# A change to a kernel

A Trainium2 kernel in Tile for eight cores. Each change is traced through the code before it is run; then its result is given, and at the end why.

## The inputs

From the reference program:

~~~python
kernel_name = 'mk_adj_preln_d2_adj_r2_ec9bae'
~~~

The reference program's inputs, by name, type and shape, before any split over the cores:

~~~text
x: bfloat16 [32, 256, 512]
adj: bfloat16 [32, 256, 256]
L0_gnn_router_w: bfloat16 [512, 4]
L0_gnn_router_b: bfloat16 [4]
L0_gnn_expert_w: bfloat16 [4, 512, 512]
L0_gnn_bn_gamma: bfloat16 [4, 512]
L0_gnn_bn_beta: bfloat16 [4, 512]
L1_gnn_Wq: bfloat16 [512, 512]
L1_gnn_Wk: bfloat16 [512, 512]
L1_gnn_Wv: bfloat16 [512, 512]
L1_gnn_Wo: bfloat16 [512, 512]
~~~

## The kernel

This version passes the check below.

~~~python
from concourse import mybir, bass
from concourse.masks import make_identity
from concourse.libnrt import (PhysicalAddress, get_dma_mask_from_physical,
                              logical_to_physical_core_id)
dt = mybir.dt
AF = mybir.ActivationFunctionType
ALU = mybir.AluOpType
AX = mybir.AxisListType
bf, f32, i32 = dt.bfloat16, dt.float32, dt.int32
GROUPS = [list(range(8))]
B = 4
SCALE = 512.0 ** -0.5
SHIFT = 20.0
def input_shard_spec():
    s = ("core_a", "core_b", "hbm")
    return {"x": (s, None, None), "adj": (s, None, None)}
def kernel(tc, ins, outs):
    nc = tc.nc
    x, adj = ins["x"], ins["adj"]
    out = outs[0]
    V, S, G, T = nc.vector, nc.scalar, nc.gpsimd, nc.tensor
    with tc.sbuf_pool(name="sb", bufs=1) as sb, tc.sbuf_pool(name="wk", bufs=2) as wk, \
            tc.psum_pool(name="ps", bufs=2) as ps:
        def psS():
            return ps.tile([128, 2, 512], f32, name="psS", tag="S", bufs=2)
        def psM(name="psM"):
            return ps.tile([128, 512], f32, name=name, tag="M", bufs=2)
        def psO():
            return ps.tile([128, 2, 4, 33], f32, name="psO", tag="O", bufs=2)
        S.preload_act_table_set("natural_log_exp_and_others")
        xn = [sb.tile([128, 2, 512], bf, name=f"xn{b}", tag=f"xn{b}") for b in range(B)]
        adjT = [sb.tile([128, 2, 256], bf, name=f"adjT{b}") for b in range(B)]
        W = sb.tile([128, 4 * 4 * 512], bf, name="W")
        xT = [sb.tile([128, 4, 256], bf, name=f"xT{b}") for b in range(B)]
        for b in range(B):
            nc.sync.dma_start(out=xn[b][:], in_=x[b].rearrange("(t p) d -> p t d", p=128))
        for b in range(B):
            nc.sync.dma_start_transpose(out=adjT[b][:], in_=adj[b])
        rw = sb.tile([128, 4, 4], bf, name="rw")
        G.dma_start(out=rw[:], in_=ins["L0_gnn_router_w"][:, :].rearrange("(k p) e -> p k e", p=128))
        rb = sb.tile([128, 4], bf, name="rb")
        G.dma_start(out=rb[:], in_=ins["L0_gnn_router_b"][:].unsqueeze(0).to_broadcast([128, 4]))
        gb = sb.tile([32, 128], bf, name="gb")
        G.dma_start(out=gb[0:16, :], in_=ins["L0_gnn_bn_gamma"][:, :].rearrange("e (k p) -> (e k) p", p=128))
        G.dma_start(out=gb[16:32, :], in_=ins["L0_gnn_bn_beta"][:, :].rearrange("e (k p) -> (e k) p", p=128))
        for e in range(4):
            S.dma_start(out=W[:, e * 2048:(e + 1) * 2048].rearrange("p (k d) -> p k d", k=4),
                        in_=ins["L0_gnn_expert_w"][e].rearrange("(k p) d -> p k d", p=128))
        for b in range(B):
            nc.sync.dma_start_transpose(out=xT[b][:], in_=x[b])
        wT = {}
        for n in ("Wq", "Wk", "Wv", "Wo"):
            wT[n] = sb.tile([128, 4, 512], bf, name=n)
            nc.sync.dma_start_transpose(out=wT[n][:], in_=ins["L1_gnn_" + n][:, :])
        ident = sb.tile([128, 128], bf, name="ident")
        make_identity(nc, ident[:])
        ones_m = sb.tile([128, 128], bf, name="ones_m")
        V.memset(ones_m[:], 1.0 / 512.0)
        ones_f = sb.tile([128, 128], f32, name="ones_f")
        V.memset(ones_f[:], 1.0)
        ones_c = sb.tile([128, 1], bf, name="ones_c")
        V.memset(ones_c[:], 1.0)
        eps = sb.tile([128, 1], f32, name="eps")
        V.memset(eps[:], 1e-5)
        shift = sb.tile([128, 1], f32, name="shift")
        V.memset(shift[:], -SHIFT)
        desc = sb.tile([128, 4], f32, name="desc")
        for e in range(4):
            V.memset(desc[:, e:e + 1], float(4 - e))
        Vg = [sb.tile([128, 2, 16, 33], bf, name=f"Vg{b}") for b in range(B)]
        for b in range(B):
            G.memset(Vg[b][:, :, :, 32:33], 1.0)
        h = [sb.tile([128, 2, 512], bf, name=f"h{b}", tag=f"h{b}") for b in range(B)]
        for b in range(B):
            st = wk.tile([128, 2, 6], f32, name="st1")
            mv = wk.tile([128, 2, 2], f32, name="mv1")
            rs = wk.tile([128, 2], f32, name="rs1")
            nb = wk.tile([128, 2], f32, name="nb1")
            for t in range(2):
                V.bn_stats(st[:, t, :], xn[b][:, t, :])
                V.bn_aggr(mv[:, t, :], st[:, t, :])
            S.activation(rs[:], mv[:, :, 1], AF.Ln, bias=eps[:])
            S.activation(rs[:], rs[:], AF.Exp, scale=-0.5)
            V.scalar_tensor_tensor(nb[:], mv[:, :, 0], -1.0, rs[:], op0=ALU.mult, op1=ALU.mult)
            for t in range(2):
                S.activation(h[b][:, t, :], xn[b][:, t, :], AF.Relu, scale=rs[:, t:t + 1], bias=nb[:, t:t + 1])
        Gt = [sb.tile([128, 4, 256], bf, name=f"Gt{b}", tag=f"Gt{b}") for b in range(B)]
        hs_ps = psM("hs_ps")
        for b in range(B):
            for k in range(4):
                for m in range(2):
                    T.matmul(hs_ps[:, b * 4 + k:b * 4 + k + 1], lhsT=h[b][:, m, k * 128:(k + 1) * 128],
                             rhs=ones_c[:], start=(m == 0), stop=(m == 1))
            g_ps = psS()
            for k in range(4):
                for m in range(2):
                    T.matmul(g_ps[:, k // 2, (k % 2) * 256:(k % 2) * 256 + 256],
                             lhsT=h[b][:, m, k * 128:(k + 1) * 128], rhs=adjT[b][:, m, :],
                             start=(m == 0), stop=(m == 1))
            for j in range(2):
                eng = V.tensor_copy if j == 0 else S.copy
                eng(Gt[b][:, 2 * j:2 * j + 2, :].rearrange("p a n -> p (a n)"), g_ps[:, j, :])
        hs = sb.tile([128, 4, 4], f32, name="hs")
        V.tensor_copy(hs[:].rearrange("p b k -> p (b k)"), hs_ps[:, 0:16])
        pr = sb.tile([128, 4, 4, 4], f32, name="pr")
        V.tensor_tensor(pr[:], hs[:].unsqueeze(2).to_broadcast([128, 4, 4, 4]),
                        rw[:].rearrange("p k e -> p e k").unsqueeze(1).to_broadcast([128, 4, 4, 4]), ALU.mult)
        prs = sb.tile([128, 16], f32, name="prs")
        V.tensor_reduce(prs[:].rearrange("p (b e) -> p b e", b=4), pr[:], axis=AX.X, op=ALU.add)
        sc_ps = psM("sc_ps")
        T.matmul(sc_ps[:, 0:16], lhsT=ones_f[:], rhs=prs[:], start=True, stop=True)
        sc = sb.tile([128, 4, 4], f32, name="sc")
        V.scalar_tensor_tensor(sc[:], sc_ps[:, 0:16].rearrange("p (b e) -> p b e", b=4), 1.0 / 256.0,
                               rb[:].unsqueeze(1).to_broadcast([128, 4, 4]), op0=ALU.mult, op1=ALU.add)
        mx = sb.tile([128, 4], f32, name="mx")
        V.tensor_reduce(mx[:], sc[:], axis=AX.X, op=ALU.max)
        eq = sb.tile([128, 4, 4], f32, name="eq")
        V.tensor_tensor(eq[:], sc[:], mx[:].unsqueeze(2).to_broadcast([128, 4, 4]), ALU.is_ge)
        V.tensor_tensor(eq[:], eq[:], desc[:].unsqueeze(1).to_broadcast([128, 4, 4]), ALU.mult)
        m2 = sb.tile([128, 4], f32, name="m2")
        V.tensor_reduce(m2[:], eq[:], axis=AX.X, op=ALU.max)
        idx = sb.tile([128, 4], i32, name="idx")
        V.tensor_scalar(idx[:], m2[:], -2048.0, 4.0 * 2048.0, op0=ALU.mult, op1=ALU.add)
        oh = sb.tile([128, 4, 4], f32, name="oh")
        V.tensor_tensor(oh[:], eq[:], m2[:].unsqueeze(2).to_broadcast([128, 4, 4]), ALU.is_equal)
        gt_ps = ps.tile([128, 32], bf, name="gt_ps", tag="M", bufs=2)
        T.transpose(gt_ps[:], gb[:], ident[0:32, 0:32])
        gbT = sb.tile([128, 32], f32, name="gbT")
        V.tensor_copy(gbT[:], gt_ps[:])
        outT = [sb.tile([128, 4, 256], bf, name=f"outT{b}", tag=f"xn{b}") for b in range(B)]
        st2 = sb.tile([128, B, 4, 6], f32, name="st2")
        for b in range(B):
            off = T.value_load(idx[0:1, b:b + 1], min_val=0, max_val=3 * 2048)
            o_ps = psS()
            for j in range(4):
                for k in range(4):
                    T.matmul(o_ps[:, j // 2, (j % 2) * 256:(j % 2) * 256 + 256],
                             lhsT=W[:, bass.ds(off + (k * 512 + j * 128), 128)], rhs=Gt[b][:, k, :],
                             start=(k == 0), stop=(k == 3))
            for j in range(4):
                V.bn_stats(st2[:, b, j, :], o_ps[:, j // 2, (j % 2) * 256:(j % 2) * 256 + 256])
            for j in range(2):
                S.copy(outT[b][:, 2 * j:2 * j + 2, :].rearrange("p a n -> p (a n)"), o_ps[:, j, :])
        ss = sb.tile([128, B, 2, 4], f32, name="ss")
        tmp = sb.tile([128, B, 4, 2], f32, name="tmp")
        me = st2[:].rearrange("p b j (s c) -> p (b j) s c", c=3)
        tmp_v = tmp[:].rearrange("p b j s -> p (b j) s")
        V.tensor_tensor(tmp_v, me[:, :, :, 1], me[:, :, :, 1], ALU.mult)
        V.scalar_tensor_tensor(tmp_v, tmp_v, 128.0, me[:, :, :, 2], op0=ALU.mult, op1=ALU.add)
        V.tensor_tensor(ss[:, :, 1, :], tmp[:, :, :, 0], tmp[:, :, :, 1], ALU.add)
        V.tensor_tensor(ss[:, :, 0, :], st2[:, :, :, 1], st2[:, :, :, 4], ALU.add)
        V.tensor_scalar(ss[:, :, 0, :], ss[:, :, 0, :], 128.0, None, op0=ALU.mult)
        con = sb.tile([128, 4, 8, 4], f32, name="con")
        for e in range(4):
            V.tensor_tensor(con[:, e], ss[:].rearrange("p b s j -> p (s j) b"),
                            oh[:, :, e].unsqueeze(1).to_broadcast([128, 8, 4]), ALU.mult)
        pay = sb.tile([128, 36], f32, name="pay")
        V.tensor_reduce(pay[:, 0:32], con[:].rearrange("p e s b -> p (e s) b"), axis=AX.X, op=ALU.add)
        V.tensor_reduce(pay[:, 32:36], oh[:].rearrange("p b e -> p e b"), axis=AX.X, op=ALU.add)
        allp = sb.tile([128, 8, 36], f32, name="allp")
        with tc.collective(replica_groups=GROUPS, shared_outs=[allp[:]], sems=1) as cc:
            inc = cc.remote_dma_broadcast_einops(allp[:], pay[:], remote_sem=cc.sems[0],
                                                 repeat="R p f -> S p R f")
            cc.wait_inc(cc.sems[0], inc, acquire=[allp[:]])
        tot = sb.tile([128, 36], f32, name="tot")
        V.tensor_reduce(tot[:], allp[:].rearrange("p r f -> p f r"), axis=AX.X, op=ALU.add)
        cnt = sb.tile([128, 4], f32, name="cnt")
        V.tensor_scalar(cnt[:], tot[:, 32:36], 256.0, 1.0, op0=ALU.mult, op1=ALU.max)
        V.reciprocal(cnt[:], cnt[:])
        mom = sb.tile([128, 4, 8], f32, name="mom")
        V.tensor_tensor(mom[:], tot[:, 0:32].rearrange("p (e s) -> p e s", e=4),
                        cnt[:].unsqueeze(2).to_broadcast([128, 4, 8]), ALU.mult)
        var = sb.tile([128, 4, 4], f32, name="var")
        V.tensor_tensor(var[:], mom[:, :, 0:4], mom[:, :, 0:4], ALU.mult)
        V.tensor_tensor(var[:], mom[:, :, 4:8], var[:], ALU.subtract)
        V.tensor_scalar(var[:], var[:], 1e-5, 1e-30, op0=ALU.add, op1=ALU.max)
        S.activation(var[:], var[:], AF.Ln)
        S.activation(var[:], var[:], AF.Exp, scale=-0.5)
        AB = sb.tile([128, 4, 8], f32, name="AB")
        V.tensor_tensor(AB[:, :, 0:4], var[:], gbT[:, 0:16].rearrange("p (e k) -> p e k", e=4), ALU.mult)
        t3 = sb.tile([128, 4, 4], f32, name="t3")
        V.tensor_tensor(t3[:], mom[:, :, 0:4], AB[:, :, 0:4], ALU.mult)
        V.tensor_tensor(AB[:, :, 4:8], gbT[:, 16:32].rearrange("p (e k) -> p e k", e=4), t3[:], ALU.subtract)
        sel = sb.tile([128, B, 8, 4], f32, name="sel")
        for b in range(B):
            V.tensor_tensor(sel[:, b], AB[:].rearrange("p e s -> p s e"),
                            oh[:, b, :].unsqueeze(1).to_broadcast([128, 8, 4]), ALU.mult)
        abb = sb.tile([128, B, 8], f32, name="abb")
        V.tensor_reduce(abb[:].rearrange("p b s -> p (b s)"), sel[:].rearrange("p b s e -> p (b s) e"),
                        axis=AX.X, op=ALU.add)
        eb = [sb.tile([128, 512], bf, name=f"eb{b}") for b in range(B)]
        for b in range(B):
            S.activation(eb[b][:], adjT[b][:].rearrange("p m n -> p (m n)"), AF.Exp, scale=2.0)
        recv = [sb.tile([128, 8, 1024], bf, name=f"recv{b}") for b in range(B)]
        def store(b):
            cc.wait_inc(cc.sems[b], incs[b], acquire=[recv[b][:]])
            for r in range(8):
                nc.sync.dma_start(out=out[4 * r + b].rearrange("(t p) d -> p t d", p=128),
                                  in_=recv[b][:, r].rearrange("p (t d) -> p t d", t=2))
        incs = {}
        with tc.collective(replica_groups=GROUPS, shared_outs=[r[:] for r in recv], sems=B) as cc:
            for b in range(B):
                x1T = sb.tile([128, 4, 256], bf, name=f"x1T{b}", tag=f"Gt{b}")
                for j in range(4):
                    V.tensor_scalar(x1T[:, j, :], outT[b][:, j, :], abb[:, b, j:j + 1], abb[:, b, 4 + j:5 + j],
                                    op0=ALU.mult, op1=ALU.add)
                V.tensor_scalar(x1T[:], x1T[:], 0.0, None, op0=ALU.max)
                V.tensor_tensor(x1T[:], x1T[:], xT[b][:], ALU.add)
                ln_ps = psM("ln_ps")
                for k in range(4):
                    T.matmul(ln_ps[:, 0:256], lhsT=ones_m[:], rhs=x1T[:, k, :], start=(k == 0), stop=(k == 3))
                xc = wk.tile([128, 4, 256], bf, name="xc")
                V.tensor_tensor(xc[:], x1T[:], ln_ps[:, 0:256].unsqueeze(1).to_broadcast([128, 4, 256]),
                                ALU.subtract)
                sq = wk.tile([128, 4, 256], bf, name="sq")
                S.activation(sq[:], xc[:], AF.Square)
                va_ps = psM("va_ps")
                for k in range(4):
                    T.matmul(va_ps[:, 0:256], lhsT=ones_m[:], rhs=sq[:, k, :], start=(k == 0), stop=(k == 3))
                rl = wk.tile([128, 256], f32, name="rl")
                S.activation(rl[:], va_ps[:, 0:256], AF.Ln, bias=eps[:])
                rb2 = wk.tile([128, 256], bf, name="rb2")
                S.activation(rb2[:], rl[:], AF.Exp, scale=-0.5)
                V.tensor_scalar(xc[:], xc[:], 0.0, None, op0=ALU.max)
                h2 = wk.tile([128, 4, 256], bf, name="h2")
                V.tensor_tensor(h2[:], xc[:], rb2[:].unsqueeze(1).to_broadcast([128, 4, 256]), ALU.mult)
                qT = wk.tile([128, 4, 256], bf, name="qT")
                kT = wk.tile([128, 4, 256], bf, name="kT")
                for d2 in range(2):
                    for dst, wn in ((qT, "Wq"), (kT, "Wk")):
                        p = psM("qk_ps")
                        for d in range(2):
                            for k in range(4):
                                T.matmul(p[:, d * 256:d * 256 + 256],
                                         lhsT=wT[wn][:, k, (2 * d2 + d) * 128:(2 * d2 + d + 1) * 128],
                                         rhs=h2[:, k, :], start=(k == 0), stop=(k == 3))
                        V.tensor_copy(dst[:, 2 * d2:2 * d2 + 2, :].rearrange("p a n -> p (a n)"), p[:])
                for m in range(2):
                    p = psM("v_ps")
                    for k in range(4):
                        T.matmul(p[:], lhsT=h2[:, k, m * 128:(m + 1) * 128], rhs=wT["Wv"][:, k, :],
                                 start=(k == 0), stop=(k == 3))
                    S.copy(Vg[b][:, m, :, 0:32], p[:].rearrange("p (h d) -> p h d", h=16))
                on = wk.tile([128, 2, 512], bf, name="on")
                for g in range(4):
                    op = psO()
                    for pr_ in range(2):
                        sp = psS()
                        for hh in range(2):
                            r0 = 32 * (2 * pr_ + hh)
                            for m in range(2):
                                T.matmul(sp[:, hh, m * 256:(m + 1) * 256],
                                         lhsT=kT[r0:r0 + 32, g, m * 128:(m + 1) * 128],
                                         rhs=qT[r0:r0 + 32, g, :], start=True, stop=True)
                        pt = wk.tile([128, 2, 512], bf, name="pt", bufs=4)
                        S.activation(pt[:], sp[:], AF.Exp, scale=SCALE, bias=shift[:])
                        p2 = wk.tile([128, 2, 512], bf, name="p2", bufs=4)
                        eng = G if (pr_ == 1 and g % 2 == 1) else V
                        eng.tensor_tensor(p2[:], pt[:], eb[b][:].unsqueeze(1).to_broadcast([128, 2, 512]), ALU.mult)
                        for hh in range(2):
                            hl = 2 * pr_ + hh
                            for n in range(2):
                                for m in range(2):
                                    T.matmul(op[:, n, hl, :],
                                             lhsT=p2[:, hh, m * 256 + n * 128:m * 256 + n * 128 + 128],
                                             rhs=Vg[b][:, m, 4 * g + hl, :], start=(m == 0), stop=(m == 1))
                    rc = wk.tile([128, 2, 4], f32, name="rc", bufs=4)
                    V.reciprocal(rc[:], op[:, :, :, 32])
                    V.tensor_tensor(on[:, :, g * 128:(g + 1) * 128].rearrange("p n (h d) -> p n h d", h=4),
                                    op[:, :, :, 0:32], rc[:].unsqueeze(3).to_broadcast([128, 2, 4, 32]), ALU.mult)
                t_ps = ps.tile([128, 4, 256], bf, name="t_ps", tag="M", bufs=2)
                for g in range(4):
                    for n in range(2):
                        T.transpose(t_ps[:, g, n * 128:(n + 1) * 128], on[:, n, g * 128:(g + 1) * 128], ident[:])
                oT = wk.tile([128, 4, 256], bf, name="oT")
                V.tensor_copy(oT[:], t_ps[:])
                y = sb.tile([128, 2, 512], bf, name=f"y{b}", tag=f"h{b}")
                for n in range(2):
                    p = psM("y_ps")
                    for k in range(4):
                        T.matmul(p[:], lhsT=oT[:, k, n * 128:(n + 1) * 128], rhs=wT["Wo"][:, k, :],
                                 start=(k == 0), stop=False)
                    for k in range(4):
                        T.matmul(p[:, k * 128:(k + 1) * 128], lhsT=x1T[:, k, n * 128:(n + 1) * 128], rhs=ident[:],
                                 start=False, stop=(k == 3))
                    S.copy(y[:, n, :], p[:])
                if b < B - 1:
                    incs[b] = cc.remote_dma_broadcast_einops(recv[b][:], y[:].rearrange("p t d -> p (t d)"),
                                                             remote_sem=cc.sems[b], repeat="R p f -> S p R f")
                    if b > 0:
                        store(b - 1)
                    continue
                store(b - 1)
                nc.sync.dma_start(out=out[b].rearrange("(t p) d -> p t d", p=128), in_=y[:])
                for arm in tc.SwitchCoreId([mybir.EngineType.Pool, mybir.EngineType.SP], n=128):
                    r = arm.logical % 8
                    if r == 0:
                        cc.wait_inc(cc.sems[b], 3 * 16 + 4 * 8, acquire=[recv[b][:]])
                        for rr in range(1, 8):
                            nc.sync.dma_start(out=out[4 * rr + b].rearrange("(t p) d -> p t d", p=128),
                                              in_=recv[b][:, rr].rearrange("p (t d) -> p t d", t=2))
                    else:
                        dst = logical_to_physical_core_id(arm.logical - r, arm.node_id_4, trn_type="TRN2")
                        pa = PhysicalAddress.from_phys(dst)
                        cc.remote_dma(recv[b][:, r], y[:].rearrange("p t d -> p (t d)"), remote_sem=cc.sems[b],
                                      pid=pa.pnc, routing_id=pa.rid,
                                      dma_engine_mask=get_dma_mask_from_physical(arm.pa.phys, dst))
~~~

## The check

Each version is built for the chip and then run in the instruction-level simulator with its race detector on. The run must end, and the outputs must be finite and agree with the reference within bounds. A version can fail by a data race, a semaphore race, a deadlock, NaN or inf, wrong values, a read of memory that it has not written, or a refusal by the build. The simulator fills memory that was never written with NaN and refuses most reads of bytes that still belong to an earlier tile. Tile gives a tile its slot at its first write; tiles of one tag take their slots in the order in which the code first writes them, while other ready work may be reordered; a deadlock over slots is found when the kernel is built.

## Change 1, to the kernel above

~~~diff
--- before.py
+++ after.py
@@ -46,12 +46,11 @@
         for e in range(4):
             S.dma_start(out=W[:, e * 2048:(e + 1) * 2048].rearrange("p (k d) -> p k d", k=4),
                         in_=ins["L0_gnn_expert_w"][e].rearrange("(k p) d -> p k d", p=128))
-        for b in range(B):
-            nc.sync.dma_start_transpose(out=xT[b][:], in_=x[b])
-        wT = {}
+        wT, wn = {}, {}
         for n in ("Wq", "Wk", "Wv", "Wo"):
             wT[n] = sb.tile([128, 4, 512], bf, name=n)
-            nc.sync.dma_start_transpose(out=wT[n][:], in_=ins["L1_gnn_" + n][:, :])
+            wn[n] = sb.tile([128, 4, 512], bf, name="n" + n)
+            nc.sync.dma_start(out=wn[n][:], in_=ins["L1_gnn_" + n].rearrange("(o p) i -> p o i", p=128))
         ident = sb.tile([128, 128], bf, name="ident")
         make_identity(nc, ident[:])
         ones_m = sb.tile([128, 128], bf, name="ones_m")
@@ -127,7 +126,7 @@
         T.transpose(gt_ps[:], gb[:], ident[0:32, 0:32])
         gbT = sb.tile([128, 32], f32, name="gbT")
         V.tensor_copy(gbT[:], gt_ps[:])
-        outT = [sb.tile([128, 4, 256], bf, name=f"outT{b}", tag=f"xn{b}") for b in range(B)]
+        outT = [sb.tile([128, 4, 256], bf, name=f"outT{b}") for b in range(B)]
         st2 = sb.tile([128, B, 4, 6], f32, name="st2")
         for b in range(B):
             off = T.value_load(idx[0:1, b:b + 1], min_val=0, max_val=3 * 2048)
@@ -188,6 +187,24 @@
         abb = sb.tile([128, B, 8], f32, name="abb")
         V.tensor_reduce(abb[:].rearrange("p b s -> p (b s)"), sel[:].rearrange("p b s e -> p (b s) e"),
                         axis=AX.X, op=ALU.add)
+        for i, n in enumerate(("Wq", "Wk", "Wv", "Wo")):
+            w_ps = ps.tile([128, 4, 512], bf, name="w_ps", tag="S", bufs=2)
+            for o in range(4):
+                for k in range(4):
+                    T.transpose(w_ps[:, k, o * 128:(o + 1) * 128], wn[n][:, o, k * 128:(k + 1) * 128], ident[:])
+            if i % 2 == 0:
+                S.copy(wT[n][:], w_ps[:])
+            else:
+                V.tensor_copy(wT[n][:], w_ps[:])
+        for b in range(B):
+            x_ps = ps.tile([128, 4, 256], bf, name="x_ps", tag="M", bufs=2)
+            for t in range(2):
+                for k in range(4):
+                    T.transpose(x_ps[:, k, t * 128:(t + 1) * 128], xn[b][:, t, k * 128:(k + 1) * 128], ident[:])
+            if b % 2 == 0:
+                S.copy(xT[b][:], x_ps[:])
+            else:
+                V.tensor_copy(xT[b][:], x_ps[:])
         eb = [sb.tile([128, 512], bf, name=f"eb{b}") for b in range(B)]
         for b in range(B):
             S.activation(eb[b][:], adjT[b][:].rearrange("p m n -> p (m n)"), AF.Exp, scale=2.0)
@@ -199,19 +216,29 @@
                                   in_=recv[b][:, r].rearrange("p (t d) -> p t d", t=2))
         incs = {}
         with tc.collective(replica_groups=GROUPS, shared_outs=[r[:] for r in recv], sems=B) as cc:
-            for b in range(B):
-                x1T = sb.tile([128, 4, 256], bf, name=f"x1T{b}", tag=f"Gt{b}")
-                for j in range(4):
-                    V.tensor_scalar(x1T[:, j, :], outT[b][:, j, :], abb[:, b, j:j + 1], abb[:, b, 4 + j:5 + j],
-                                    op0=ALU.mult, op1=ALU.add)
-                V.tensor_scalar(x1T[:], x1T[:], 0.0, None, op0=ALU.max)
-                V.tensor_tensor(x1T[:], x1T[:], xT[b][:], ALU.add)
+            yt = {}
+            def prologue(b):
+                x1T = x1s[b]
+                if b == 0:
+                    for j in range(4):
+                        V.tensor_scalar(x1T[:, j, :], outT[b][:, j, :], abb[:, b, j:j + 1],
+                                        abb[:, b, 4 + j:5 + j], op0=ALU.mult, op1=ALU.add)
+                    V.tensor_scalar(x1T[:], x1T[:], 0.0, None, op0=ALU.max)
+                    V.tensor_tensor(x1T[:], x1T[:], xT[b][:], ALU.add)
+                else:
+                    for j in range(4):
+                        G.tensor_scalar(x1T[:, j, :], outT[b][:, j, :], abb[:, b, j:j + 1],
+                                        abb[:, b, 4 + j:5 + j], op0=ALU.mult, op1=ALU.add)
+                    G.tensor_scalar(x1T[:], x1T[:], 0.0, None, op0=ALU.max)
+                    G.tensor_tensor(x1T[:], x1T[:], xT[b][:], ALU.add)
+                yield
                 ln_ps = psM("ln_ps")
                 for k in range(4):
                     T.matmul(ln_ps[:, 0:256], lhsT=ones_m[:], rhs=x1T[:, k, :], start=(k == 0), stop=(k == 3))
                 xc = wk.tile([128, 4, 256], bf, name="xc")
                 V.tensor_tensor(xc[:], x1T[:], ln_ps[:, 0:256].unsqueeze(1).to_broadcast([128, 4, 256]),
                                 ALU.subtract)
+                yield
                 sq = wk.tile([128, 4, 256], bf, name="sq")
                 S.activation(sq[:], xc[:], AF.Square)
                 va_ps = psM("va_ps")
@@ -224,34 +251,38 @@
                 V.tensor_scalar(xc[:], xc[:], 0.0, None, op0=ALU.max)
                 h2 = wk.tile([128, 4, 256], bf, name="h2")
                 V.tensor_tensor(h2[:], xc[:], rb2[:].unsqueeze(1).to_broadcast([128, 4, 256]), ALU.mult)
-                qT = wk.tile([128, 4, 256], bf, name="qT")
-                kT = wk.tile([128, 4, 256], bf, name="kT")
+                yield
                 for d2 in range(2):
-                    for dst, wn in ((qT, "Wq"), (kT, "Wk")):
+                    for dst, wn_ in ((qTs[b], "Wq"), (kTs[b], "Wk")):
                         p = psM("qk_ps")
                         for d in range(2):
                             for k in range(4):
                                 T.matmul(p[:, d * 256:d * 256 + 256],
-                                         lhsT=wT[wn][:, k, (2 * d2 + d) * 128:(2 * d2 + d + 1) * 128],
+                                         lhsT=wT[wn_][:, k, (2 * d2 + d) * 128:(2 * d2 + d + 1) * 128],
                                          rhs=h2[:, k, :], start=(k == 0), stop=(k == 3))
                         V.tensor_copy(dst[:, 2 * d2:2 * d2 + 2, :].rearrange("p a n -> p (a n)"), p[:])
-                for m in range(2):
-                    p = psM("v_ps")
-                    for k in range(4):
-                        T.matmul(p[:], lhsT=h2[:, k, m * 128:(m + 1) * 128], rhs=wT["Wv"][:, k, :],
-                                 start=(k == 0), stop=(k == 3))
-                    S.copy(Vg[b][:, m, :, 0:32], p[:].rearrange("p (h d) -> p h d", h=16))
-                on = wk.tile([128, 2, 512], bf, name="on")
+                        if d2 == 1 or dst is kTs[b]:
+                            yield
+                    if d2 == 0:
+                        for m in range(2):
+                            p = psM("v_ps")
+                            for k in range(4):
+                                T.matmul(p[:], lhsT=h2[:, k, m * 128:(m + 1) * 128], rhs=wT["Wv"][:, k, :],
+                                         start=(k == 0), stop=(k == 3))
+                            S.copy(Vg[b][:, m, :, 0:32], p[:].rearrange("p (h d) -> p h d", h=16))
+                        yield
+            def attend(b):
+                on = ons[b] = wk.tile([128, 2, 512], bf, name="on")
                 for g in range(4):
                     op = psO()
                     for pr_ in range(2):
                         sp = psS()
-                        for hh in range(2):
-                            r0 = 32 * (2 * pr_ + hh)
-                            for m in range(2):
+                        for m in range(2):
+                            for hh in range(2):
+                                r0 = 32 * (2 * pr_ + hh)
                                 T.matmul(sp[:, hh, m * 256:(m + 1) * 256],
-                                         lhsT=kT[r0:r0 + 32, g, m * 128:(m + 1) * 128],
-                                         rhs=qT[r0:r0 + 32, g, :], start=True, stop=True)
+                                         lhsT=kTs[b][r0:r0 + 32, g, m * 128:(m + 1) * 128],
+                                         rhs=qTs[b][r0:r0 + 32, g, :], start=True, stop=True)
                         pt = wk.tile([128, 2, 512], bf, name="pt", bufs=4)
                         S.activation(pt[:], sp[:], AF.Exp, scale=SCALE, bias=shift[:])
                         p2 = wk.tile([128, 2, 512], bf, name="p2", bufs=4)
@@ -264,44 +295,74 @@
                                     T.matmul(op[:, n, hl, :],
                                              lhsT=p2[:, hh, m * 256 + n * 128:m * 256 + n * 128 + 128],
                                              rhs=Vg[b][:, m, 4 * g + hl, :], start=(m == 0), stop=(m == 1))
-                    rc = wk.tile([128, 2, 4], f32, name="rc", bufs=4)
-                    V.reciprocal(rc[:], op[:, :, :, 32])
-                    V.tensor_tensor(on[:, :, g * 128:(g + 1) * 128].rearrange("p n (h d) -> p n h d", h=4),
-                                    op[:, :, :, 0:32], rc[:].unsqueeze(3).to_broadcast([128, 2, 4, 32]), ALU.mult)
+                        if pr_ == 1:
+                            V.reciprocal(rcs[:, b, g], op[:, :, :, 32])
+                            V.tensor_tensor(on[:, :, g * 128:(g + 1) * 128].rearrange("p n (h d) -> p n h d", h=4),
+                                            op[:, :, :, 0:32],
+                                            rcs[:, b, g].unsqueeze(3).to_broadcast([128, 2, 4, 32]), ALU.mult)
+                        yield
+            def epilogue(b):
+                on = ons[b]
                 t_ps = ps.tile([128, 4, 256], bf, name="t_ps", tag="M", bufs=2)
                 for g in range(4):
                     for n in range(2):
                         T.transpose(t_ps[:, g, n * 128:(n + 1) * 128], on[:, n, g * 128:(g + 1) * 128], ident[:])
                 oT = wk.tile([128, 4, 256], bf, name="oT")
                 V.tensor_copy(oT[:], t_ps[:])
-                y = sb.tile([128, 2, 512], bf, name=f"y{b}", tag=f"h{b}")
+                yield
+                y = yt[b] = sb.tile([128, 2, 512], bf, name=f"y{b}", tag=f"h{b}")
                 for n in range(2):
                     p = psM("y_ps")
                     for k in range(4):
                         T.matmul(p[:], lhsT=oT[:, k, n * 128:(n + 1) * 128], rhs=wT["Wo"][:, k, :],
                                  start=(k == 0), stop=False)
                     for k in range(4):
-                        T.matmul(p[:, k * 128:(k + 1) * 128], lhsT=x1T[:, k, n * 128:(n + 1) * 128], rhs=ident[:],
+                        T.matmul(p[:, k * 128:(k + 1) * 128], lhsT=x1s[b][:, k, n * 128:(n + 1) * 128], rhs=ident[:],
                                  start=False, stop=(k == 3))
                     S.copy(y[:, n, :], p[:])
+                    yield
                 if b < B - 1:
                     incs[b] = cc.remote_dma_broadcast_einops(recv[b][:], y[:].rearrange("p t d -> p (t d)"),
                                                              remote_sem=cc.sems[b], repeat="R p f -> S p R f")
                     if b > 0:
                         store(b - 1)
-                    continue
-                store(b - 1)
-                nc.sync.dma_start(out=out[b].rearrange("(t p) d -> p t d", p=128), in_=y[:])
-                for arm in tc.SwitchCoreId([mybir.EngineType.Pool, mybir.EngineType.SP], n=128):
-                    r = arm.logical % 8
-                    if r == 0:
-                        cc.wait_inc(cc.sems[b], 3 * 16 + 4 * 8, acquire=[recv[b][:]])
-                        for rr in range(1, 8):
-                            nc.sync.dma_start(out=out[4 * rr + b].rearrange("(t p) d -> p t d", p=128),
-                                              in_=recv[b][:, rr].rearrange("p (t d) -> p t d", t=2))
-                    else:
-                        dst = logical_to_physical_core_id(arm.logical - r, arm.node_id_4, trn_type="TRN2")
-                        pa = PhysicalAddress.from_phys(dst)
-                        cc.remote_dma(recv[b][:, r], y[:].rearrange("p t d -> p (t d)"), remote_sem=cc.sems[b],
-                                      pid=pa.pnc, routing_id=pa.rid,
-                                      dma_engine_mask=get_dma_mask_from_physical(arm.pa.phys, dst))
+            rcs = sb.tile([128, B, 4, 2, 4], f32, name="rcs")
+            ons = {}
+            x1s = [sb.tile([128, 4, 256], bf, name=f"x1T{b}", tag=f"Gt{b}") for b in range(B)]
+            qTs = [sb.tile([128, 4, 256], bf, name=f"qT{b}") for b in range(B)]
+            kTs = [sb.tile([128, 4, 256], bf, name=f"kT{b}") for b in range(B)]
+            for _ in prologue(0):
+                pass
+            side = []
+            for b in range(B):
+                if b + 1 < B:
+                    side.append(prologue(b + 1))
+                for _ in attend(b):
+                    while side:
+                        try:
+                            next(side[0])
+                            break
+                        except StopIteration:
+                            side.pop(0)
+                while side:
+                    for _ in side.pop(0):
+                        pass
+                side = [epilogue(b)]
+            for _ in side.pop():
+                pass
+            store(B - 2)
+            b, y = B - 1, yt[B - 1]
+            nc.sync.dma_start(out=out[b].rearrange("(t p) d -> p t d", p=128), in_=y[:])
+            for arm in tc.SwitchCoreId([mybir.EngineType.Pool, mybir.EngineType.SP], n=128):
+                r = arm.logical % 8
+                if r == 0:
+                    cc.wait_inc(cc.sems[b], 3 * 16 + 4 * 8, acquire=[recv[b][:]])
+                    for rr in range(1, 8):
+                        nc.sync.dma_start(out=out[4 * rr + b].rearrange("(t p) d -> p t d", p=128),
+                                          in_=recv[b][:, rr].rearrange("p (t d) -> p t d", t=2))
+                else:
+                    dst = logical_to_physical_core_id(arm.logical - r, arm.node_id_4, trn_type="TRN2")
+                    pa = PhysicalAddress.from_phys(dst)
+                    cc.remote_dma(recv[b][:, r], y[:].rearrange("p t d -> p (t d)"), remote_sem=cc.sems[b],
+                                  pid=pa.pnc, routing_id=pa.rid,
+                                  dma_engine_mask=get_dma_mask_from_physical(arm.pa.phys, dst))
~~~

### Trace

1. Hunks in order.
 - The transposing DMAs of `xT` and `wT` go. A new dict `wn` holds four `[128, 4, 512]` bf16 tiles named "nWq" to "nWo" in `sb`, loaded by plain DMA.
 - `outT` loses `tag=f"xn{b}"`, so its four tiles get slots of their own.
 - PE transposes fill `wT` through PSUM tag "S" and `xT` through tag "M".
 - The batch loop is split into the generators `prologue`, `attend` and `epilogue`. `x1T` arithmetic for b ≥ 1 moves to `G`. Score matmuls swap their `m` and `hh` loops.
 - `rc` (wk, 4 bufs) becomes `rcs` in `sb`. `qT` and `kT` leave `wk` (2 bufs each) for four `sb` tiles each.
 - The tail (store, last output, `SwitchCoreId`) moves after the loop with its text unchanged.

2. Does `wT` get the old layout? The old DMA put W[o, k*128+p] at `wT[p, k, o]`. `wn[n][p, o, i]` is W[o*128+p, i]; transposing `wn[n][:, o, k*128:(k+1)*128]` into `w_ps[:, k, o*128:...]` gives the same element. For n="Wq", o=0, k=3, bytes 3072 to 3327 of the tile are written, inside its second bank. The tile is 4096 bytes, two banks, the same as `psS`. `xT` likewise: `x_ps[:, k, t*128:...]` holds x[t*128+col, k*128+p]. Writers precede readers, and the copies go out on S and V, which may read PSUM. Runs are 128 two-byte elements with even starts, so the pairwise write of a 2-byte transpose, which the Trainium skill describes under PSUM, puts each element at its own address.

3. Is `xn[b]` still intact when the new transposes read it? Its tag used to be handed to `outT[b]`. Now `outT` has its own slot, so `xn[b]` keeps x; the line `outT = [... name=f"outT{b}") ...]` settles it.

4. Name clash: `wn` was a loop variable in the old QK code. It is now `wn_` in `for dst, wn_ in ((qTs[b], "Wq"), (kTs[b], "Wk"))`, indexing `wT[wn_]`. No overwrite of the dict.

5. Generators by hand. `prologue(0)` runs out entirely. At b=0 `side` is [prologue(1)], with 7 yields: x1T, xc, h2, k of d2=0, v, q of d2=1, k of d2=1. `attend(0)` yields 8 times, so prologue(1) finishes within it. At b=1 `side` is [epilogue(0), prologue(2)]: 3 + 7 yields, drained by the `while side` after the loop. At b=3 only epilogue(2) is there; it calls `store(1)`, whose `incs[1]` was set in epilogue(1). After the last epilogue, `store(2)` finds `incs[2]`. `qTs[b]`, `kTs[b]` and `Vg[b]` are filled before `attend(b)`.

6. Could tag slots close a cycle? "M" tiles are each read out before the next yield: `ln_ps` is consumed by the `xc` line, `t_ps` by the `oT` copy, `p` by its own copy. `on` has two slots; `attend(1)` writes the second while `epilogue(0)` reads the first, and `on` of b=2 comes after epilogue(0) was drained. `y{b}` takes `h{b}`, whose last reader is the g_ps stage. No cycle shows.

7. Row tiles and banks. In `attend`, hh=0 writes `sp[:, 0, ...]` (first bank) from row tile r0 and hh=1 writes `sp[:, 1, ...]` (second bank) from r0+32. With the swapped loops neighbours are on different row tiles but also different banks, and within one `sp` tile each bank sees only one row tile. That order is safe against the different-row-tile collision.

8. GpSimd operands: `G.tensor_scalar` reads `outT`, `abb` and writes `x1T`, all SBUF; `G.tensor_tensor` reads `xT`. No PSUM.

9. Space. Growth is large: does SBUF hold it? Bytes per partition, `sb` first:
 - xn 4×2048 = 8192; adjT 4×1024 = 4096; W 8192×2 = 16384; xT 8192: 36864.
 - wT 4×4096 = 16384 and wn 16384: 69632.
 - Vg 4×2112 = 8448; h (with y) 8192; Gt (with x1T) 8192: 94464.
 - outT 8192; eb 4096: 106752.
 - recv 4×8×1024×2 = 65536: 172288.
 - qT 8192, kT 8192: 188672.
 `wk`: xc, sq, h2, on, oT at 2×2048 each = 20480: 209152. rl 2048 and rb2 1024: 212224. pt 4×2048 and p2 4×2048: 228608.
 Small tiles: constants and router inputs (rw, rb, gb, ident, ones, eps, shift, desc) 1346; hs to gbT 752; st2 to abb, with allp 1152, con 512 and sel 512, 3632; rcs 512; the st1 group 160. Together 6402.
 Total 235010 bytes, about 229.5 KiB, before padding.

10. Against the limit: the Trainium skill gives 224 KiB active per partition (229376 bytes) and about 208 KiB (212992) usable after the descriptor scratch. The total is over the second by about 22000 bytes and over even the first by 5634.

11. Cross-check with the passing version: take off wn 16384, outT 8192, the net 8192 for qT/kT (16384 now, 2×2×2048 before) and 384 for rcs against rc. That leaves 201858 bytes, 197.1 KiB, which fits in 208 KiB; so the sum is consistent with the code that builds.

12. Can slots be shared to escape this? Without `offset=`, only tiles of one tag share slots. wn, outT, qT and kT have names of their own and no shared `tag=`; both pools are opened in one `with` that spans the kernel, so neither returns its space to the other. The space of W, wn or `xn` after its last read serves only its own tag.

13. Weighing: data flow, ordering and PSUM use trace clean. The one fault is capacity: the pools ask for about 229.5 KiB per partition where about 208 are usable. It is met on every schedule, at allocation, before anything runs. The forecast is a refusal by the build for lack of SBUF space.

Verdict before the run: the build refuses it (chance of passing: 4 in 100).

### Result

The version was refused by the build.

~~~text
ValueError: Not enough space for pool "wk" with 39.3125 kb per partition, max_allocated=0 in MemoryType.SB. There was 17.28125 kb per partition left
Pool allocated at kernel.py:27
~~~

## Trying a fix

Steps 9 to 13 found this fault. The message's 39.3125 kb is pool "wk", 40256 bytes with padding; 17.28125 kb, 17696 bytes, remain beside `sb`. A repair must free 22560 bytes. Sharing tags between tiles with disjoint lives supplies them and keeps the new schedule.

~~~diff
--- before.py
+++ after.py
@@ -50,5 +50,5 @@
         for n in ("Wq", "Wk", "Wv", "Wo"):
             wT[n] = sb.tile([128, 4, 512], bf, name=n)
-            wn[n] = sb.tile([128, 4, 512], bf, name="n" + n)
+            wn[n] = sb.tile([128, 4, 512], bf, name="n" + n, tag="n" + n)
             nc.sync.dma_start(out=wn[n][:], in_=ins["L1_gnn_" + n].rearrange("(o p) i -> p o i", p=128))
         ident = sb.tile([128, 128], bf, name="ident")
@@ -127,5 +127,5 @@
         gbT = sb.tile([128, 32], f32, name="gbT")
         V.tensor_copy(gbT[:], gt_ps[:])
-        outT = [sb.tile([128, 4, 256], bf, name=f"outT{b}") for b in range(B)]
+        outT = [sb.tile([128, 4, 256], bf, name=f"outT{b}", tag=f"Gt{b}") for b in range(B)]
         st2 = sb.tile([128, B, 4, 6], f32, name="st2")
         for b in range(B):
@@ -329,7 +329,7 @@
             rcs = sb.tile([128, B, 4, 2, 4], f32, name="rcs")
             ons = {}
-            x1s = [sb.tile([128, 4, 256], bf, name=f"x1T{b}", tag=f"Gt{b}") for b in range(B)]
-            qTs = [sb.tile([128, 4, 256], bf, name=f"qT{b}") for b in range(B)]
-            kTs = [sb.tile([128, 4, 256], bf, name=f"kT{b}") for b in range(B)]
+            x1s = [sb.tile([128, 4, 256], bf, name=f"x1T{b}", tag=f"xn{b}") for b in range(B)]
+            qTs = [sb.tile([128, 4, 256], bf, name=f"qT{b}", tag=("nWq", "nWk")[b % 2]) for b in range(B)]
+            kTs = [sb.tile([128, 4, 256], bf, name=f"kT{b}", tag=("nWv", "nWo")[b % 2]) for b in range(B)]
             for _ in prologue(0):
                 pass
~~~

`outT` in the `Gt` slots saves 8192 bytes; `qT` and `kT` in the `wn` slots save 16384. The 24576 bytes freed exceed 22560 by 2016. Each `outT[b]` follows the last read of `Gt[b]`, `x1T` follows the transposes of `xn`, and `qT2` follows `attend(0)`, so no slot cycle shows. The risks are a thin margin and a fault that the refusal hid in the interleaved generators; both look small. Chance of passing: 85 in 100.

The patched version passed the check.

The run confirms the cause and the byte count: both pools fit and the check passes; the patched version was not run on a chip. The patch cures the fault for the check, since the bytes are no longer requested. It gives up some freedom: `outT[b]` now waits for every expert matmul that reads `Gt[b]`, and the third and fourth `qT` and `kT` reuse the slots of the first and second.

## Why change 1 failed

Without `offset=`, slots are shared only within a tag, and both pools stand open over the whole kernel, so their sums must fit together in the usable space of about 208 KiB that the Trainium skill gives on its SBUF page. With the space left, `sb` recounts to 195136 bytes and the pools' limit to 212832, 160 under 208 KiB; those 160 are unaccounted for. Before the change `outT` lay in the `xn{b}` slots, `qT` and `kT` rotated over two slots each in `wk`, and no staging copy of the weights existed.

On a chip. The build refuses this version, so no program exists and nothing reaches a chip.

The trace in hindsight. The forecast was right, by the right cause. Steps 9 to 12 decided it: the byte sum of both pools, the limit, the check against the passing version and the absence of shared tags. Recounted, 235010 bytes before padding holds, as do 5634 over 229376 and 201858 for the passing version; the excess over 212992 is 22018. One remark in step 1 is inexact, without bearing on the verdict: the tail's text is not quite unchanged, since `store(b - 1)` became `store(B - 2)` and the line `b, y = B - 1, yt[B - 1]` was added, to the same effect. The refusal settles only the space question. The clean findings on yields, PSUM tags, banks and GpSimd operands concern lines that the patched version leaves in place, and that version passed. No step rested on left-out lines.

To carry over. When a change gives tiles their own names in place of shared tags, or adds staging copies beside large receive buffers, add up all pools that are open together, in bytes, against about 208 KiB per partition. While its pool is open, a buffer whose last read has passed frees nothing unless a tag, a view or `offset=` reuses it.
